# A change to a kernel

A Trainium2 kernel in Tile. Each change is traced through the code before it is run; then its result is given, and at the end why.

## The inputs

From the reference program:

~~~python
kernel_name = 'mk_gnn_resnorm_d1_gnn_r8_99b27d'
_drawn_inputs = setup_inputs
def setup_inputs(seed: int=0):
    np.random.seed(seed)
    _w = jnp.asarray
    def _rec_inputs():
        import jax
        import jax.numpy as jnp
        _gk = jax.random.key(seed)
        x = -0.0003713 + 1 * jax.random.normal(jax.random.fold_in(_gk, 1), (6250, 128), jnp.float32)
        _s = jax.random.randint(jax.random.fold_in(_gk, 2), (100000,), 0, 6250, jnp.int32)
        _d = jax.random.randint(jax.random.fold_in(_gk, 3), (100000,), 0, 6250, jnp.int32)
        _loop = jnp.arange(6250, dtype=jnp.int32)
        src = jnp.concatenate([_s, _d, _loop])
        dst = jnp.concatenate([_d, _s, _loop])
        _o = jnp.argsort(dst, stable=True)
        src = src[_o]
        dst = dst[_o]
        edge_attr_128 = 5.93493e-05 + 1.00006 * jax.random.normal(jax.random.fold_in(_gk, 11), (206250, 128), jnp.float32)
        return (x, src, dst, edge_attr_128)
    x, src, dst, edge_attr_128 = _rec_inputs()
    def _L0_gnn_setup():
        import jax, jax.numpy as jnp
        import numpy as np
        N_NODES = 12500
        N_EDGES = 75000
        HIDDEN = 128
        key = jax.random.key(seed)
        ks = jax.random.split(key, 12)
        s = 0.05
        x = jax.random.normal(ks[0], (N_NODES, HIDDEN), dtype=jnp.float32)
        edge_index = jax.random.randint(ks[1], (2, N_EDGES), 0, N_NODES, dtype=jnp.int64)
        edge_features = jax.random.normal(ks[2], (N_EDGES, HIDDEN), dtype=jnp.float32)
        global_feat = jax.random.normal(ks[3], (1, HIDDEN), dtype=jnp.float32)
        W_c = jax.random.normal(ks[4], (3 * HIDDEN, HIDDEN), dtype=jnp.float32) * s
        b_c = jnp.zeros((HIDDEN,), dtype=jnp.float32)
        W1 = jax.random.normal(ks[5], (HIDDEN, HIDDEN), dtype=jnp.float32) * s
        b1 = jnp.zeros((HIDDEN,), dtype=jnp.float32)
        W2 = jax.random.normal(ks[6], (HIDDEN, HIDDEN), dtype=jnp.float32) * s
        b2 = jnp.zeros((HIDDEN,), dtype=jnp.float32)
        W3 = jax.random.normal(ks[7], (HIDDEN, HIDDEN), dtype=jnp.float32) * s
        b3 = jnp.zeros((HIDDEN,), dtype=jnp.float32)
        return {'x': x, 'edge_index': edge_index, 'edge_features': edge_features, 'global_feat': global_feat, 'W_c': W_c, 'b_c': b_c, 'W1': W1, 'b1': b1, 'W2': W2, 'b2': b2, 'W3': W3, 'b3': b3}
    _L0_gnn_all = _L0_gnn_setup()
    _L0_gnn_in = {k: v for k, v in _L0_gnn_all.items() if k in ('global_feat', 'W_c', 'b_c', 'W1', 'b1', 'W2', 'b2', 'W3', 'b3')}
    del _L0_gnn_all
    return {'x': x, 'src': src, 'dst': dst, 'edge_attr_128': edge_attr_128, 'L0_gnn_global_feat': _L0_gnn_in['global_feat'], 'L0_gnn_W_c': _L0_gnn_in['W_c'], 'L0_gnn_b_c': _L0_gnn_in['b_c'], 'L0_gnn_W1': _L0_gnn_in['W1'], 'L0_gnn_b1': _L0_gnn_in['b1'], 'L0_gnn_W2': _L0_gnn_in['W2'], 'L0_gnn_b2': _L0_gnn_in['b2'], 'L0_gnn_W3': _L0_gnn_in['W3'], 'L0_gnn_b3': _L0_gnn_in['b3']}
def setup_inputs(seed=0):
    import zlib
    import numpy as np
    out = dict(_drawn_inputs(seed))
    spreads = {'L0_gnn_b_c': (0.0, 0.8),
     'L0_gnn_b1': (0.0, 0.8),
     'L0_gnn_b2': (0.0, 0.303),
     'L0_gnn_b3': (0.0, 0.1)}
    factors = {}
    for name, (base, spread) in spreads.items():
        noise = np.random.default_rng([zlib.crc32(name.encode()), seed]).standard_normal(out[name].shape)
        drawn = base * np.exp(spread * noise) if base else spread * noise
        out[name] = jnp.asarray(drawn.astype(out[name].dtype))
    for name, factor in factors.items():
        out[name] = (out[name] * factor).astype(out[name].dtype)
    return out
~~~

## The kernel

This version passes the check below.

~~~python
from contextlib import ExitStack
import concourse.bass as bass
import concourse.tile as tile
from concourse import mybir
from concourse._compat import with_exitstack
F32 = mybir.dt.float32
BF16 = mybir.dt.bfloat16
I32 = mybir.dt.int32
U8 = mybir.dt.uint8
AF = mybir.ActivationFunctionType
ALU = mybir.AluOpType
DVE = mybir.EngineType.DVE
PSUM = bass.MemoryType.PSUM
P = 128
BL = 2 * P
LOAD_COLS = 10
EPS = 1e-5
GROUPS = ((40, 1), (120, 2), (200, 4), (240, 4), (240, 4), (240, 4), (212, 4), (140, 2), (88, 2),
          (44, 1))
CHUNK_ROWS = 1024
PLACES = 3
DIRECT = 48
SET = 12
WIDE = 512
QUAD = 2
FILL = 4
POS_COLS = 20
PART_COLS = 60
AHEAD = (0.75, 0.95, 0.9, 0.75)
LEAD = 3
TABLES = 6
NO_SYNC = mybir.DependencyInfo(mybir.DependencyClass.NoSync, mybir.DependencyReason.SCHED_ONLY)
@with_exitstack
def kernel_body(
    ctx: ExitStack,
    tc: tile.TileContext,
    x: bass.AP,
    src: bass.AP,
    edge_attr: bass.AP,
    global_feat: bass.AP,
    w_c: bass.AP,
    b_c: bass.AP,
    w1: bass.AP,
    b1: bass.AP,
    w2: bass.AP,
    b2: bass.AP,
    w3: bass.AP,
    b3: bass.AP,
    out: bass.AP,
):
    nc = tc.nc
    N, D = x.shape
    E = edge_attr.shape[0]
    assert D == P and E >= P
    NB = N // BL + 1
    T, R = divmod(E, P)
    TC = T + (R > 0)
    W = D + 1
    groups = []
    ND = min(DIRECT, T) // QUAD * QUAD
    c0 = ND
    for size, sub in GROUPS:
        c1 = min(TC, c0 + size)
        if c1 > c0:
            nsc = ((c1 - c0) * P + NB * (sub * P - 1)) // (sub * P)
            groups.append((c0, c1, sub, nsc))
        c0 = c1
    assert c0 == TC
    G = len(groups)
    assert all(nsc * sub * P <= 1 << 16 for _, _, sub, nsc in groups)
    NSC_MAX = max(g[3] for g in groups)
    C_MAX = max(g[1] - g[0] for g in groups)
    const = ctx.enter_context(tc.tile_pool(name="const", bufs=1))
    dram = ctx.enter_context(tc.tile_pool(name="dram", bufs=1, space=bass.MemoryType.DRAM))
    iota_f = const.tile([P, WIDE], F32, name="iota_f")
    nc.gpsimd.iota(iota_f, pattern=[[1, WIDE]], base=0, channel_multiplier=0,
                   allow_small_or_imprecise_dtypes=True)
    part_f = const.tile([P, 1], F32, name="part_f")
    nc.gpsimd.iota(part_f, pattern=[[0, 1]], base=0, channel_multiplier=1,
                   allow_small_or_imprecise_dtypes=True)
    ones = const.tile([P, P], F32, name="ones")
    nc.vector.memset(ones, 1.0)
    ones_h = const.tile([P, P], BF16, name="ones_h")
    nc.vector.memset(ones_h, 1.0)
    upto_h = const.tile([P, P], BF16, name="upto_h")
    nc.vector.tensor_scalar(upto_h, iota_f[:, :P], part_f, -1.0, op0=ALU.is_le, op1=ALU.mult)
    scale_h = const.tile([2, P], BF16, name="scale_h")
    nc.vector.memset(scale_h, 1.0)
    nc.vector.memset(scale_h[:1, :], 256.0)
    pick = const.tile([2, 2], F32, name="pick")
    nc.vector.tensor_scalar(pick, iota_f[:2, :2], part_f[:2], None, op0=ALU.is_equal)
    ident = const.tile([P, P], F32, name="ident")
    nc.vector.tensor_scalar(ident, iota_f[:, :P], part_f, None, op0=ALU.is_equal)
    sums_t = const.tile([P, NB * BL], F32, name="sums_t")
    c_bias = const.tile([P, 1], F32, name="c_bias")
    wc_sb = const.tile([P, 3, D], F32, name="wc_sb")
    w_sb = {n: const.tile([P, D], F32, name=f"{n}_sb") for n in ("w1", "w2", "w3")}
    cols = const.tile([P, 4], F32, name="cols")
    b3_row = const.tile([1, D], F32, name="b3_row")
    z_x = const.tile([P, N], F32, name="z_x")
    fold = const.tile([P, 2, D], F32, name="fold")
    z_bias = const.tile([P, 1], F32, name="z_bias")
    neg_b2 = const.tile([P, 1], F32, name="neg_b2")
    b3_all = const.tile([P, D], F32, name="b3_all")
    rows_of = [nsc * sub * P for _, _, sub, nsc in groups]
    places = [dram.tile([max(rows_of[i::PLACES]), W], F32, name=f"place{i}")
              for i in range(min(G, PLACES))]
    place_of = [g % PLACES for g in range(G)]
    filled_to = [0] * len(places)
    put = {"last": None, "todo": []}
    def put_dma(engine, out, in_):
        ins = engine.dma_start(out, in_).ins
        if put["last"] is not None:
            tc.add_manual_dep(ins, put["last"].name, NO_SYNC, reason="one order of all transfers")
        put["last"] = ins
    def rows_dma(out, in_):
        for _ in range(2):
            if put["todo"]:
                put["todo"].pop(0)()
        put_dma(nc.sync, out, in_)
    def sync_dma(out, in_):
        put_dma(nc.sync, out, in_)
    def node_rows_of(pool, n0, n, bufs=2):
        t = pool.tile([P, 4, D], F32, name="x_sb", bufs=bufs)
        if n // P:
            sync_dma(t[:, :n // P, :],
                             x[n0:n0 + n // P * P, :].rearrange("(b p) d -> p b d", p=P))
        if n % P:
            sync_dma(t[:n % P, n // P, :], x[n0 + n // P * P:n0 + n, :])
        return t
    with ExitStack() as phase:
        keep = phase.enter_context(tc.tile_pool(name="keep", bufs=1))
        per = phase.enter_context(tc.tile_pool(name="per", bufs=2))
        hots_p = phase.enter_context(tc.tile_pool(name="in_block", bufs=4))
        rows_p = phase.enter_context(tc.tile_pool(name="rows", bufs=LEAD + 2))
        chunks_p = phase.enter_context(tc.tile_pool(name="chunks", bufs=4))
        direct_p = phase.enter_context(tc.tile_pool(name="direct", bufs=1))
        hots = phase.enter_context(tc.tile_pool(name="hots", bufs=2))
        ps = phase.enter_context(tc.tile_pool(name="ps", bufs=1, space=PSUM))
        iota_ps = ps.tile([P, BL], F32, name="iota_ps")
        nc.vector.tensor_copy(iota_ps, iota_f[:, :BL])
        src_i = keep.tile([P, TC], I32, name="src_i")
        block = keep.tile([P, TC], BF16, name="block")
        low = keep.tile([P, TC], F32, name="low")
        chunk_i = keep.tile([NB, NSC_MAX], F32, name="chunk_i")
        fill = keep.tile([P, FILL * W], F32, name="fill")
        def whole_nodes(c0, c1):
            n = c1 - c0
            part = src_i[:, c0:c1]
            node = per.tile([P, C_MAX], F32, name="node", bufs=1)[:, :n]
            wrap = per.tile([P, C_MAX], F32, name="wrap", bufs=1)[:, :n]
            nc.vector.tensor_copy(node, part)
            nc.vector.tensor_scalar(wrap, node, 0.0, float(N), op0=ALU.is_lt, op1=ALU.mult)
            nc.vector.tensor_add(node, node, wrap)
            nc.vector.tensor_scalar(node, node, -1.0, float(N), op0=ALU.max, op1=ALU.min)
            nc.vector.tensor_scalar(wrap, node, 0.0, float(N + 1), op0=ALU.is_lt, op1=ALU.mult)
            nc.vector.tensor_add(part, node, wrap)
            return part, node, wrap
        def node_codes(c0, c1):
            n = c1 - c0
            part, node, wrap = whole_nodes(c0, c1)
            part_i = wrap.bitcast(I32)
            nc.vector.tensor_scalar(part_i, part, BL.bit_length() - 1, None, op0=ALU.arith_shift_right)
            nc.vector.tensor_copy(block[:, c0:c1], part_i)
            if R and c1 == TC:
                none = keep.tile([P, 1], F32, name="none")
                nc.vector.tensor_scalar(none, part_f, R - 0.5, 128.0, op0=ALU.is_gt, op1=ALU.mult)
                nc.vector.tensor_add(block[:, T:TC], block[:, T:TC], none)
            low_i = node.bitcast(I32)
            nc.vector.tensor_scalar(low_i, part, BL - 1, None, op0=ALU.bitwise_and)
            nc.vector.tensor_copy(low[:, c0:c1], low_i)
            for g, (a, b, _, _) in enumerate(groups):
                a, b = max(a, c0), min(b, c1)
                if a < b:
                    nc.vector.tensor_scalar(low[:, a:b], low[:, a:b], float(1 + BL * g), None,
                                            op0=ALU.add)
        def fill_rows(g):
            if g >= G:
                return []
            place = place_of[g]
            r0, r1 = filled_to[place], max(filled_to[place], rows_of[g])
            filled_to[place] = r1
            def one(r):
                k = min(FILL, (r1 - r) // P)
                sync_dma(
                    places[place][r:r + P * k, :].rearrange("(p k) c -> p (k c)", p=P),
                    fill[:, :k * W])
            return [lambda r=r: one(r) for r in range(r0, r1, P * FILL)]
        offs_of, pos_of = {}, {}
        def positions(g):
            c0, c1, sub, nsc = groups[g]
            sc = sub * P
            steps = []
            parts = [(a, min(c1, a + PART_COLS)) for a in range(c0, c1, PART_COLS)]
            in_block, so_far, got = {}, {}, {}
            pos = per.tile([P, C_MAX], I32, name="pos")
            pos_of[g] = pos
            def by_col(t):
                return t[:, :NB * POS_COLS].rearrange("p (b g) -> p b g", b=NB)
            def count(k):
                a, b = parts[k]
                n = b - a
                flat = hots_p.tile([P, NB * PART_COLS], BF16, name="ib")[:, :NB * n]
                ib = flat.rearrange("p (b g) -> p b g", b=NB)
                in_block[k] = flat, ib
                nc.vector.tensor_tensor(
                    ib, block[:, a:b].unsqueeze(1).to_broadcast([P, NB, n]),
                    iota_ps[:, :NB].unsqueeze(2).to_broadcast([P, NB, n]), op=ALU.is_equal)
            def count2(k):
                if k == 0:
                    small = ps.tile([P, 4, P], F32, name="small", bufs=2)
                    got["sum"] = by_col(small.rearrange("p a b -> p (a b)"))
                n = parts[k][1] - parts[k][0]
                for j0 in range(0, n, POS_COLS):
                    j1 = min(n, j0 + POS_COLS)
                    nc.tensor.matmul(
                        got["sum"][:, :, :j1 - j0], ones_h, in_block[k][1][:, :, j0:j1],
                        start=(k == 0 and j0 == 0), stop=(k == len(parts) - 1 and j1 == n))
            def totals():
                wide = min(POS_COLS, c1 - c0)
                size_f = per.tile([P, NB], F32, name="size_f")
                size_i = per.tile([P, NB], I32, name="size_i")
                size = per.tile([P, NB], F32, name="size")
                end = per.tile([P, NB], F32, name="end")
                start = per.tile([P, NB], I32, name="start")
                half = per.tile([2, 2, NB], I32, name="half")
                low_f = per.tile([2, NB], F32, name="low_f")
                begin = per.tile([2, NB], BF16, name="begin")
                nc.vector.tensor_reduce(
                    size_f, got.pop("sum")[:, :, :wide],
                    axis=mybir.AxisListType.X, op=ALU.add)
                nc.vector.tensor_scalar(size_i, size_f, float(sc - 1), None, op0=ALU.add)
                nc.vector.tensor_scalar(size_i, size_i, sc.bit_length() - 1, None,
                                        op0=ALU.arith_shift_right)
                nc.vector.tensor_copy(size, size_i)
                nc.vector.tensor_tensor_scan(end, ones[:, :NB], size, 0.0,
                                             op0=ALU.mult, op1=ALU.add)
                nc.vector.tensor_sub(size, end, size)
                nc.vector.tensor_scalar(start, size, float(sc), None, op0=ALU.mult)
                nc.vector.tensor_scalar(half[:, 0], start[:2], 8, None, op0=ALU.arith_shift_right)
                nc.vector.tensor_scalar(half[:, 1], start[:2], 255, None, op0=ALU.bitwise_and)
                nc.vector.tensor_scalar(low_f, half[:, 1], pick[:, 1:2], None, op0=ALU.mult)
                nc.vector.scalar_tensor_tensor(begin, half[:, 0], pick[:, 0:1], low_f,
                                               op0=ALU.mult, op1=ALU.add)
                got["end"], got["begin"] = end, begin
            def scan(k):
                n = parts[k][1] - parts[k][0]
                t = per.tile([P, NB * PART_COLS], BF16, name="so_far")[:, :NB * n]
                so_far[k] = t.rearrange("p (b g) -> p b g", b=NB)
                last = per.tile([P, NB + 1], BF16, name="last")
                more = per.tile([P, NB], BF16, name="more")
                with nc.allow_low_precision("whole numbers up to 256"):
                    nc.vector.tensor_tensor_scan(
                        t, iota_ps[:, 1:2].to_broadcast([P, NB * n]), in_block[k][0], 0.0,
                        op0=ALU.mult, op1=ALU.add)
                    nc.vector.memset(last[:, :1], 0.0)
                    nc.vector.tensor_copy(last[:, 1:], so_far[k][:, :, n - 1])
                    if k:
                        nc.vector.tensor_sub(more, got["past"], last[:, :NB])
                    else:
                        nc.vector.tensor_scalar(more, last[:, :NB], -1.0, None, op0=ALU.mult)
                    got["more", k] = more
                    if k + 1 < len(parts):
                        got["past"] = per.tile([P, NB], BF16, name="past")
                        nc.vector.tensor_add(got["past"], more, last[:, 1:])
            def place(k, j0, j1):
                m = j1 - j0
                pr = by_col(ps.tile([P, 512], F32, name="pr", bufs=2))[:, :, :m]
                nc.tensor.matmul(pr, upto_h, in_block[k][1][:, :, j0:j1], start=True, stop=False)
                nc.tensor.matmul(pr, ones_h, so_far[k][:, :, j0:j1], start=False, stop=False)
                nc.tensor.matmul(
                    pr, ones_h, got["more", k].unsqueeze(2).to_broadcast([P, NB, m]),
                    start=False, stop=False)
                nc.tensor.matmul(pr, scale_h,
                                 got["begin"].unsqueeze(2).to_broadcast([2, NB, m]),
                                 start=False, stop=True)
                got[k, j0] = pr
            def place2(k, j0, j1):
                a = parts[k][0]
                m = j1 - j0
                at = by_col(per.tile([P, 512], F32, name="at", bufs=1))[:, :, :m]
                nc.vector.tensor_mul(at, got.pop((k, j0)), in_block[k][1][:, :, j0:j1])
                with nc.allow_low_precision("whole numbers below 2^24"):
                    nc.vector.tensor_reduce(
                        pos[:, a - c0 + j0:a - c0 + j1], at.rearrange("p b g -> p g b"),
                        axis=mybir.AxisListType.X, op=ALU.add)
            def chunk_map():
                small = ps.tile([P, 4, P], F32, name="small", bufs=2)
                end_t = per.tile([NB, 1], F32, name="end_t")
                nc.tensor.transpose(small[:NB, 0, :], got["end"], ident)
                nc.vector.tensor_copy(end_t, small[:NB, 0, :1])
                ended = per.tile([NB, NSC_MAX], F32, name="ended")
                nc.vector.tensor_scalar(ended[:, :nsc], chunk_i[:, :nsc], end_t, None,
                                        op0=ALU.is_ge)
                offs = per.tile([1, NSC_MAX], I32, name="offs", bufs=3)
                offs_of[g] = offs
                flat = ps.tile([P, 4, P], F32, name="small", bufs=2).rearrange("p a b -> p (a b)")
                nc.tensor.matmul(flat[:1, :nsc], ones[:NB, :1], ended[:, :nsc],
                                 start=True, stop=True)
                nc.vector.tensor_scalar(offs[:, :nsc], flat[:1, :nsc], float(NB - 1), float(BL),
                                        op0=ALU.min, op1=ALU.mult)
            for k in range(len(parts)):
                steps.append(lambda k=k: count(k))
                if k:
                    steps.append(lambda k=k: count2(k - 1))
            steps.append(lambda: count2(len(parts) - 1))
            steps.append(totals)
            todo = []
            steps.append(lambda: scan(0))
            for k, (a, b) in enumerate(parts):
                for j0 in range(0, b - a, POS_COLS):
                    j1 = min(b - a, j0 + POS_COLS)
                    if j1 == b - a and k + 1 < len(parts):
                        steps.append(lambda k=k: scan(k + 1))
                    steps.append(lambda k=k, j0=j0, j1=j1: place(k, j0, j1))
                    todo.append(lambda k=k, j0=j0, j1=j1: place2(k, j0, j1))
                    if len(todo) > 1:
                        steps.append(todo.pop(0))
            steps += todo
            steps.append(chunk_map)
            return steps
        def reduce_steps(g):
            c0, c1, sub, nsc = groups[g]
            per_load = min(8, CHUNK_ROWS // (sub * P))
            src_rows = places[place_of[g]]
            loads = [(s, min(per_load, nsc - s)) for s in range(0, nsc, per_load)]
            chunks, hot_of = {}, {}
            def load(i):
                s, k = loads[i]
                t = chunks_p.tile([P, CHUNK_ROWS // P, W], F32, name="chunks")
                chunks[i] = t
                sync_dma(
                    t[:, :k * sub].rearrange("p (s j) c -> p s (j c)", j=sub),
                    src_rows[s * sub * P:(s + k) * sub * P, :].rearrange(
                        "(s p j) c -> p s (j c)", p=P, j=sub))
            def match(i):
                s, k = loads[i]
                m = k * sub
                hot = hots.tile([P, CHUNK_ROWS // P, BL], F32, name="hot")
                hot_of[i] = hot
                nc.vector.scalar_tensor_tensor(
                    hot[:, :m], chunks[i][:, :m, D:W].to_broadcast([P, m, BL]),
                    float(1 + BL * g), iota_ps.unsqueeze(1).to_broadcast([P, m, BL]),
                    op0=ALU.subtract, op1=ALU.is_equal)
            def total(i):
                s0, k = loads[i]
                _, at = nc.values_load_multi_w_load_instructions(
                    offs_of[g][:, s0:s0 + k], engines=[DVE], min_val=0, max_val=(NB - 1) * BL,
                    skip_runtime_bounds_check_because="it is held under the last block")
                t, hot = chunks.pop(i), hot_of.pop(i)
                for q in range(0, k, 2):
                    part = ps.tile([P, 2, BL], F32, name="part", bufs=2)
                    for s in range(q, min(k, q + 2)):
                        for j in range(sub):
                            nc.tensor.matmul(part[:, s - q, :], t[:, s * sub + j, :D],
                                             hot[:, s * sub + j],
                                             start=(j == 0), stop=(j == sub - 1))
                    for s in range(q, min(k, q + 2)):
                        here = sums_t[:, bass.ds(at[s], BL)]
                        nc.vector.tensor_add(here, here, part[:, s - q, :])
            steps = []
            n = len(loads)
            for i in range(min(2, n)):
                steps.append(lambda i=i: load(i))
            for i in range(n + 1):
                def one(i=i):
                    if i + 2 < n:
                        load(i + 2)
                    if i < n:
                        match(i)
                    if i:
                        total(i - 1)
                steps.append(one)
            return steps
        def node_rows():
            steps = []
            def flat():
                return ps.tile([P, 4, P], F32, name="small", bufs=2)
            def combine():
                turn = per.tile([P, 2, D], F32, name="turn", bufs=1)
                small = flat()
                nc.tensor.matmul(small[:, 0, :1], wc_sb[:, 2, :], cols[:, 3:4],
                                 start=True, stop=True)
                nc.vector.tensor_add(c_bias, small[:, 0, :1], cols[:, 0:1])
                small = flat()
                for k in range(2):
                    nc.tensor.transpose(small[:, k, :], wc_sb[:, k, :], ident)
                nc.vector.tensor_copy(turn, small[:, :2, :])
                small = flat()
                for k in range(2):
                    nc.tensor.matmul(small[:, k, :], turn[:, k, :], w_sb["w1"],
                                     start=True, stop=True)
                nc.vector.tensor_copy(fold, small[:, :2, :])
            def biases():
                small = flat()
                nc.tensor.matmul(small[:, 0, :1], w_sb["w1"], c_bias, start=True, stop=True)
                nc.vector.tensor_add(z_bias, small[:, 0, :1], cols[:, 1:2])
                nc.vector.tensor_scalar(neg_b2, cols[:, 2:3], -1.0, None, op0=ALU.mult)
                b2_all = per.tile([P, P], F32, name="b2_all", bufs=1)
                nc.vector.tensor_scalar(b2_all, ones, cols[:, 2:3], None, op0=ALU.mult)
                small = flat()
                nc.tensor.matmul(small[:, 0, :], ones[:1, :], b3_row, start=True, stop=False)
                nc.tensor.matmul(small[:, 0, :], b2_all, w_sb["w3"], start=False, stop=True)
                nc.vector.tensor_copy(b3_all, small[:, 0, :])
            x_ts = {}
            def turn(b0):
                n0, n1 = b0 * P, min(N, (b0 + 4) * P)
                x_sb = node_rows_of(per, n0, n1 - n0)
                turned = flat()
                for b in range(b0, -(-n1 // P)):
                    r = min(P, N - b * P)
                    nc.tensor.transpose(turned[:, b - b0, :r], x_sb[:r, b - b0, :], ident[:r, :r])
                x_ts[b0] = per.tile([P, 4 * P], F32, name="x_t")
                nc.vector.tensor_copy(x_ts[b0][:, :n1 - n0],
                                      turned.rearrange("p b n -> p (b n)")[:, :n1 - n0])
            def first(b0):
                n0, n1 = b0 * P, min(N, (b0 + 4) * P)
                z_ps = flat().rearrange("p b n -> p (b n)")
                nc.tensor.matmul(z_ps[:, :n1 - n0], fold[:, 0, :], x_ts.pop(b0)[:, :n1 - n0],
                                 start=True, stop=True)
                nc.vector.tensor_scalar(z_x[:, n0:n1], z_ps[:, :n1 - n0], z_bias, None,
                                        op0=ALU.add)
            steps += [combine, biases]
            for b0 in range(0, -(-N // P), 4):
                steps.append(lambda b0=b0: turn(b0))
                steps.append(lambda b0=b0: first(b0))
            return steps
        def direct_steps():
            steps = []
            if not ND:
                return steps
            NW = -(-NB * BL // WIDE)
            less = keep.tile([P, NW, ND], F32, name="less")
            rows_in, hot_of, sum_of = {}, {}, {}
            def begin():
                first = keep.tile([P, NW], F32, name="first")
                nc.gpsimd.iota(first, pattern=[[WIDE, NW]], base=0, channel_multiplier=0,
                               allow_small_or_imprecise_dtypes=True)
                part, node, _ = whole_nodes(0, ND)
                nc.vector.tensor_copy(node, part)
                nc.vector.tensor_tensor(
                    less, node.unsqueeze(1).to_broadcast([P, NW, ND]),
                    first.unsqueeze(2).to_broadcast([P, NW, ND]), op=ALU.subtract)
            def load(c):
                n = min(SET, ND - c)
                rows_in[c] = direct_p.tile([P, SET, D], F32, name="direct_rows", bufs=2)
                sync_dma(rows_in[c][:, :n],
                         edge_attr[:P * T, :].rearrange("(p t) d -> p t d", p=P)[:, c:c + n, :])
            def compare(c, w, q):
                n = min(WIDE, NB * BL - w * WIDE)
                hot = direct_p.tile([P, QUAD, WIDE], F32, name="direct_hot", bufs=3)
                hot_of[c, w, q] = hot
                for j in range(QUAD):
                    nc.scalar.activation(hot[:, j, :n], iota_f[:, :n], AF.Abs,
                                         bias=less[:, w, c + q + j:c + q + j + 1], scale=-1.0)
                nc.scalar.activation(hot[:, :, :n], hot[:, :, :n], AF.Relu, bias=ones[:, :1],
                                     scale=-1.0)
            def add(c, w, q):
                n = min(WIDE, NB * BL - w * WIDE)
                k = min(SET, ND - c)
                hot = hot_of.pop((c, w, q))
                if q == 0:
                    sum_of[c, w] = ps.tile([P, WIDE], F32, name="direct_sum", bufs=1)
                for j in range(QUAD):
                    nc.tensor.matmul(sum_of[c, w][:, :n], rows_in[c][:, q + j, :], hot[:, j, :n],
                                     start=(q + j == 0), stop=(q + j == k - 1))
                if q + QUAD == k:
                    here = sums_t[:, w * WIDE:w * WIDE + n]
                    nc.vector.tensor_add(here, here, sum_of.pop((c, w))[:, :n])
            jobs = [(c, w, q) for c in range(0, ND, SET) for w in range(NW)
                    for q in range(0, min(SET, ND - c), QUAD)]
            steps += [begin, lambda: load(0)]
            for i in range(len(jobs) + 2):
                def one(i=i):
                    if i < len(jobs):
                        c, w, q = jobs[i]
                        if (w, q) == (NW // 2, 0) and c + SET < ND:
                            load(c + SET)
                        compare(*jobs[i])
                    if i > 1:
                        add(*jobs[i - 2])
                steps.append(one)
            return steps
        pieces = []
        for g, (a, b, _, _) in enumerate(groups):
            for c in range(a, min(b, T), LOAD_COLS):
                pieces.append((g, c, min(LOAD_COLS, min(b, T) - c), P))
            if R and b == TC:
                pieces.append((g, T, 1, R))
        rows_at = {}
        def load_rows(i):
            if i >= len(pieces):
                return
            g, c, k, r = pieces[i]
            rows = rows_p.tile([P, LOAD_COLS, W], F32, name="rows")
            rows_at[i] = rows
            if r == P:
                rows_dma(
                    rows[:, :k, :D],
                    edge_attr[:P * T, :].rearrange("(p t) d -> p t d", p=P)[:, c:c + k, :])
            else:
                rows_dma(rows[:r, 0, :D], edge_attr[P * T:, :])
        def code_rows(i):
            if i >= len(pieces):
                return
            g, c, k, r = pieces[i]
            nc.scalar.copy(rows_at[i][:r, :k, D:W], low[:r, c:c + k].unsqueeze(2))
        def scatter_rows(i):
            g, c, k, r = pieces[i]
            rows = rows_at.pop(i)
            dst = places[place_of[g]][:rows_of[g], :]
            for j in range(k):
                at = pos_of[g][:r, c - groups[g][0] + j:c - groups[g][0] + j + 1]
                s = nc.gpsimd.indirect_dma_start(
                    out=dst, out_offset=bass.IndirectOffsetOnAxis(ap=at, axis=0),
                    in_=rows[:r, j, :], in_offset=None)
                tc.declare_no_dep(s.ins, group="scatter",
                                  reason="no two edges of a group have one position")
                tc.add_to_no_dep_group("scatter", s.ins)
        ET = mybir.EngineType
        with tc.manual_schedule(engines={ET.PE, ET.DVE, ET.Activation, ET.SP}):
            nc.scalar.add_instruction(mybir.InstLoadActFuncSet(
                name=nc.get_next_instruction_name(), act_func_set_id=TABLES))
            if R:
                nc.vector.memset(src_i[:, T:TC], 0)
            nc.vector.memset(fill, -1.0)
            c1 = groups[0][1]
            by_part = src[:P * T].rearrange("(p t) -> p t", p=P)
            put_dma(nc.scalar, src_i[:, ND:c1], by_part[:, ND:c1])
            put["todo"] = fill_rows(0)
            sync_dma(src_i[:, c1:T], by_part[:, c1:])
            if ND:
                sync_dma(src_i[:, :ND], by_part[:, :ND])
            if R:
                sync_dma(src_i[:R, T:TC], src[P * T:].rearrange("(p o) -> p o", o=1))
            nc.gpsimd.iota(chunk_i, pattern=[[1, NSC_MAX]], base=0, channel_multiplier=0,
                           allow_small_or_imprecise_dtypes=True)
            nc.gpsimd.memset(sums_t, 0.0)
            for i in range(LEAD):
                load_rows(i)
            while put["todo"]:
                put["todo"].pop(0)()
            node_codes(ND, c1)
            for i in range(LEAD - 1):
                code_rows(i)
            for step in positions(0):
                step()
            sync_dma(wc_sb, w_c.rearrange("(k p) d -> p k d", p=P))
            for name, w in (("w1", w1), ("w2", w2), ("w3", w3)):
                sync_dma(w_sb[name], w)
            for i, v in enumerate((b_c, b1, b2, global_feat.rearrange("o d -> (o d)"))):
                sync_dma(cols[:, i:i + 1], v.rearrange("(p o) -> p o", o=1))
            sync_dma(b3_row, b3.rearrange("(o d) -> o d", o=1))
            direct = direct_steps()
            left = [0.0] * G
            for g in range(1, G - 3):
                left[g] = max(0.0, groups[g][1] - groups[g][0]
                              - groups[g - 1][3] * groups[g - 1][2] / 3 - (26 if g == 3 else 0))
            direct_at = 0.0
            i = 0
            for g in range(G):
                mine = [q for q in range(len(pieces)) if pieces[q][0] == g]
                prep = []
                if g + 1 < G:
                    prep = [lambda g=g: node_codes(*groups[g + 1][:2])] + positions(g + 1)
                sums = reduce_steps(g - 1) if g else []
                other = node_rows() if g == min(3, G - 1) else []
                filled = fill_rows(g + 1)
                done = [0, 0, 0, 0]
                for q in mine:
                    load_rows(i + LEAD)
                    code_rows(i + LEAD - 1)
                    scatter_rows(i)
                    i += 1
                    now = []
                    for w, todo in enumerate((prep, sums, other, filled)):
                        share = min(1.0, (q - mine[0] + 1) / (AHEAD[w] * len(mine)))
                        upto = int(round(len(todo) * share))
                        now.append(todo[done[w]:upto])
                        done[w] = upto
                    if left[g]:
                        k = int(direct_at + 0.5)
                        direct_at += len(direct) * left[g] / sum(left) / len(mine)
                        now.append(direct[k:int(direct_at + 0.5)])
                    for _, _, step in sorted(
                            (((k + 0.5) / len(part), w, step) for w, part in enumerate(now)
                             for k, step in enumerate(part)), key=lambda t: t[:2]):
                        step()
            for step in reduce_steps(G - 1):
                step()
    work = ctx.enter_context(tc.tile_pool(name="work", bufs=1))
    ps = ctx.enter_context(tc.tile_pool(name="ps_mlp", bufs=1, space=PSUM))
    tiles = [(n0, min(4 * P, N - n0)) for n0 in range(0, N, 4 * P)]
    order = tiles[-1:] + tiles[:-1]
    parts = [order[:4]] + [order[i:i + 3] for i in range(4, len(order) - 3, 3)]
    parts += [order[len(parts) * 3 + 1:-1], order[-1:]]
    h1, h2, sub_z, x_of = {}, {}, {}, {}
    def blocks(w):
        return [(lo, hi, r) for lo, hi, r in ((0, w // P, P), (w // P, -(-w // P), w % P))
                if lo < hi]
    def z_of(layer, n0, w):
        z = ps.tile([P, 4 * P], F32, name="z_ps", bufs=6)
        if layer == 1:
            nc.tensor.matmul(z[:, :w], ident, z_x[:, n0:n0 + w], start=True, stop=False)
            nc.tensor.matmul(z[:, :w], fold[:, 1, :], sums_t[:, n0:n0 + w],
                             start=False, stop=True)
        else:
            nc.tensor.matmul(z[:, :w], w_sb["w2"], h1.pop(n0)[:, :w], start=True, stop=True)
        sub_z[layer, n0] = [z]
    def decay(layer, n0, w):
        away = work.tile([P, 4 * P], F32, name="away", bufs=6)
        bias = cols[:, 2:3] if layer == 2 else 0.0
        nc.scalar.activation(away[:, :w], sub_z[layer, n0][0][:, :w], AF.Abs, bias=bias)
        nc.scalar.activation(away[:, :w], away[:, :w], AF.Exp, scale=-1.0)
        sub_z[layer, n0].append(away)
    def log1p(layer, n0, w):
        away = sub_z[layer, n0][1]
        nc.scalar.activation(away[:, :w], away[:, :w], AF.Ln, bias=ones[:, :1])
    def softplus(layer, n0, w):
        z, away = sub_z.pop((layer, n0))
        h = work.tile([P, 4 * P], F32, name=f"h{layer}", bufs=4)
        least = neg_b2 if layer == 2 else 0.0
        nc.vector.scalar_tensor_tensor(h[:, :w], z[:, :w], least, away[:, :w],
                                       op0=ALU.max, op1=ALU.add)
        (h1 if layer == 1 else h2)[n0] = h
    def open_part(part):
        mv = work.tile([P, 16, nc.vector.BN_AGGR_DIM], F32, name="mv", bufs=2)
        stats = work.tile([P, 16, nc.vector.BN_STATS_DIM], F32, name="stats", bufs=2)
        return {"mv": mv, "stats": stats, "at": 0, "done": []}
    def last_layer(now, n0, w):
        mv, stats, at = now["mv"], now["stats"], now["at"]
        y_ps = ps.tile([P, 4, D], F32, name="y_ps", bufs=2)
        h = h2.pop(n0)
        for q0 in range(0, w, P):
            r = min(P, w - q0)
            nc.tensor.matmul(y_ps[:r, q0 // P, :], h[:, q0:q0 + r], w_sb["w3"],
                             start=True, stop=True)
        y = work.tile([P, 4, D], F32, name="y", bufs=8)
        for lo, hi, r in blocks(w):
            nc.vector.tensor_add(y[:r, lo:hi, :], y_ps[:r, lo:hi, :],
                                 x_of[n0][:r, lo:hi, :])
            for q in range(lo, hi):
                nc.vector.bn_stats(stats[:r, at + q, :], y[:r, q, :])
            if r < P:
                nc.vector.memset(mv[r // 32 * 32:, at + lo:at + hi, :], 1.0)
            for q in range(lo, hi):
                nc.vector.bn_aggr(mv[:r, at + q, :], stats[:r, at + q, :])
        now["done"].append((n0, w, y, at))
        now["at"] += -(-w // P)
    def norm(now, last):
        mv, nb = now["mv"], now["at"]
        rs = work.tile([P, 3, 16], F32, name="rs", bufs=2)
        v, g, t = (rs[:, k, :nb] for k in range(3))
        nc.vector.tensor_scalar(v, mv[:, :nb, 1], EPS, None, op0=ALU.add)
        nc.vector.tensor_scalar(t.bitcast(I32), v.bitcast(I32), 1, None,
                                op0=ALU.arith_shift_right)
        nc.vector.tensor_scalar(g.bitcast(I32), t.bitcast(I32), -1.0, float(0x5F3759DF),
                                op0=ALU.mult, op1=ALU.add)
        for _ in range(3):
            nc.vector.tensor_mul(t, g, g)
            nc.vector.scalar_tensor_tensor(t, t, -0.5, v, op0=ALU.mult, op1=ALU.mult)
            nc.vector.scalar_tensor_tensor(g, t, 1.5, g, op0=ALU.add, op1=ALU.mult)
        engine = nc.vector if last else nc.gpsimd
        for n0, w, y, at in now["done"]:
            for lo, hi, r in blocks(w):
                for q in range(lo, hi):
                    engine.tensor_scalar(y[:r, q, :], y[:r, q, :], mv[:r, at + q, 0:1],
                                         rs[:r, 1, at + q:at + q + 1],
                                         op0=ALU.subtract, op1=ALU.mult)
                m0 = n0 + lo * P
                sync_dma(
                    out[m0:m0 + (hi - lo) * r, :].rearrange("(b p) d -> p b d", p=r),
                    y[:r, lo:hi, :])
    for n0, w in order:
        x_of[n0] = node_rows_of(work, n0, w, bufs=len(tiles))
        for lo, hi, r in blocks(w):
            nc.gpsimd.tensor_tensor(
                x_of[n0][:r, lo:hi, :], x_of[n0][:r, lo:hi, :],
                b3_all[:r].unsqueeze(1).to_broadcast([r, hi - lo, D]), op=ALU.add)
    with tc.manual_schedule(engines={ET.PE, ET.DVE, ET.Activation, ET.SP}):
        part_of = {t: k for k, part in enumerate(parts) for t in part}
        now = None
        z_of(1, *order[0])
        for step in range(len(order) + 2):
            first, second, third = (order[k] if 0 <= k < len(order) else None
                                    for k in (step, step - 1, step - 2))
            if step + 1 < len(order):
                z_of(1, *order[step + 1])
            if second:
                z_of(2, *second)
            for layer, tile_ in ((1, first), (2, second)):
                if tile_:
                    decay(layer, *tile_)
                    log1p(layer, *tile_)
                    softplus(layer, *tile_)
            if third:
                k = part_of[third]
                if third == parts[k][0]:
                    now = open_part(parts[k])
                last_layer(now, *third)
                if third == parts[k][-1]:
                    norm(now, k == len(parts) - 1)
_PRE = "L0_gnn_"
_INS = ["x", "src", "edge_attr_128"] + [
    _PRE + n for n in ("global_feat", "W_c", "b_c", "W1", "b1", "W2", "b2", "W3", "b3")]
def kernel(**inputs):
    import numpy as np
    import concourse.bacc as bacc
    from concourse.bass_utils import run_bass_kernel_spmd
    nc = bacc.Bacc("TRN2", target_bir_lowering=False, num_devices=1)
    arrays, args = {}, []
    for name in _INS:
        a = np.ascontiguousarray(inputs[name])
        arrays[f"in_{name}"] = a
        args.append(nc.dram_tensor(f"in_{name}", a.shape, mybir.dt.from_np(a.dtype),
                                   kind="ExternalInput").ap())
    args.append(nc.dram_tensor("out_0", inputs["x"].shape, F32, kind="ExternalOutput").ap())
    with tile.TileContext(nc) as tc:
        kernel_body(tc, *args)
    r = run_bass_kernel_spmd(nc, [arrays], core_ids=[0])
    return r.results[0]["out_0"]
~~~

## The check

Each version is built for the chip and then run in the instruction-level simulator with its race detector on. The run must end, and the outputs must be finite and agree with the reference within bounds. A version can fail by a data race, a semaphore race, a deadlock, NaN or inf, wrong values, a read of memory that it has not written, or a refusal by the build. The simulator fills memory that was never written with NaN and refuses most reads of bytes that still belong to an earlier tile. Tile gives a tile its slot at its first write; tiles of one tag take their slots in the order in which the code first writes them, while other ready work may be reordered; a deadlock over slots is found when the kernel is built.

## Change 1, to the kernel above

~~~diff
--- before.py
+++ after.py
@@ -27,6 +27,7 @@
 POS_COLS = 20
 PART_COLS = 60
 AHEAD = (0.75, 0.95, 0.9, 0.75)
+SUMS = 3
 LEAD = 3
 TABLES = 6
 NO_SYNC = mybir.DependencyInfo(mybir.DependencyClass.NoSync, mybir.DependencyReason.SCHED_ONLY)
@@ -133,15 +134,15 @@
         per = phase.enter_context(tc.tile_pool(name="per", bufs=2))
         hots_p = phase.enter_context(tc.tile_pool(name="in_block", bufs=4))
         rows_p = phase.enter_context(tc.tile_pool(name="rows", bufs=LEAD + 2))
-        chunks_p = phase.enter_context(tc.tile_pool(name="chunks", bufs=4))
+        chunks_p = phase.enter_context(tc.tile_pool(name="chunks", bufs=5))
         direct_p = phase.enter_context(tc.tile_pool(name="direct", bufs=1))
-        hots = phase.enter_context(tc.tile_pool(name="hots", bufs=2))
+        hots = phase.enter_context(tc.tile_pool(name="hots", bufs=3))
         ps = phase.enter_context(tc.tile_pool(name="ps", bufs=1, space=PSUM))
         iota_ps = ps.tile([P, BL], F32, name="iota_ps")
         nc.vector.tensor_copy(iota_ps, iota_f[:, :BL])
         src_i = keep.tile([P, TC], I32, name="src_i")
         block = keep.tile([P, TC], BF16, name="block")
-        low = keep.tile([P, TC], F32, name="low")
+        low = src_i.bitcast(F32)
         chunk_i = keep.tile([NB, NSC_MAX], F32, name="chunk_i")
         fill = keep.tile([P, FILL * W], F32, name="fill")
         def whole_nodes(c0, c1):
@@ -265,7 +266,8 @@
                         nc.vector.tensor_add(got["past"], more, last[:, 1:])
             def place(k, j0, j1):
                 m = j1 - j0
-                pr = by_col(ps.tile([P, 512], F32, name="pr", bufs=2))[:, :, :m]
+                pr = by_col(ps.tile([P, 4, P], F32, name="small", bufs=2)
+                            .rearrange("p a b -> p (a b)"))[:, :, :m]
                 nc.tensor.matmul(pr, upto_h, in_block[k][1][:, :, j0:j1], start=True, stop=False)
                 nc.tensor.matmul(pr, ones_h, so_far[k][:, :, j0:j1], start=False, stop=False)
                 nc.tensor.matmul(
@@ -342,35 +344,51 @@
                     hot[:, :m], chunks[i][:, :m, D:W].to_broadcast([P, m, BL]),
                     float(1 + BL * g), iota_ps.unsqueeze(1).to_broadcast([P, m, BL]),
                     op0=ALU.subtract, op1=ALU.is_equal)
-            def total(i):
+            at_of = {}
+            pending = []
+            def product(i, q):
+                k = loads[i][1]
+                t, hot = chunks[i], hot_of[i]
+                part = ps.tile([P, 2, BL], F32, name="part", bufs=SUMS)
+                for s in range(q, min(k, q + 2)):
+                    for j in range(sub):
+                        nc.tensor.matmul(part[:, s - q, :], t[:, s * sub + j, :D],
+                                         hot[:, s * sub + j],
+                                         start=(j == 0), stop=(j == sub - 1))
+                if q + 2 >= k:
+                    del chunks[i], hot_of[i]
+                pending.append((i, q, part))
+            def add():
+                i, q, part = pending.pop(0)
                 s0, k = loads[i]
-                _, at = nc.values_load_multi_w_load_instructions(
-                    offs_of[g][:, s0:s0 + k], engines=[DVE], min_val=0, max_val=(NB - 1) * BL,
-                    skip_runtime_bounds_check_because="it is held under the last block")
-                t, hot = chunks.pop(i), hot_of.pop(i)
-                for q in range(0, k, 2):
-                    part = ps.tile([P, 2, BL], F32, name="part", bufs=2)
-                    for s in range(q, min(k, q + 2)):
-                        for j in range(sub):
-                            nc.tensor.matmul(part[:, s - q, :], t[:, s * sub + j, :D],
-                                             hot[:, s * sub + j],
-                                             start=(j == 0), stop=(j == sub - 1))
-                    for s in range(q, min(k, q + 2)):
-                        here = sums_t[:, bass.ds(at[s], BL)]
-                        nc.vector.tensor_add(here, here, part[:, s - q, :])
+                if q == 0:
+                    _, at_of[i] = nc.values_load_multi_w_load_instructions(
+                        offs_of[g][:, s0:s0 + k], engines=[DVE], min_val=0,
+                        max_val=(NB - 1) * BL,
+                        skip_runtime_bounds_check_because="it is held under the last block")
+                for s in range(q, min(k, q + 2)):
+                    here = sums_t[:, bass.ds(at_of[i][s], BL)]
+                    nc.vector.tensor_add(here, here, part[:, s - q, :])
+                if q + 2 >= k:
+                    del at_of[i]
             steps = []
             n = len(loads)
-            for i in range(min(2, n)):
+            for i in range(min(3, n)):
                 steps.append(lambda i=i: load(i))
-            for i in range(n + 1):
+            for i in range(n):
                 def one(i=i):
-                    if i + 2 < n:
-                        load(i + 2)
-                    if i < n:
-                        match(i)
-                    if i:
-                        total(i - 1)
+                    if i + 3 < n:
+                        load(i + 3)
+                    match(i)
+                    for q in range(0, loads[i][1], 2):
+                        product(i, q)
+                        while len(pending) > SUMS - 1:
+                            add()
                 steps.append(one)
+            def end():
+                while pending:
+                    add()
+            steps.append(end)
             return steps
         def node_rows():
             steps = []
@@ -448,7 +466,7 @@
                          edge_attr[:P * T, :].rearrange("(p t) d -> p t d", p=P)[:, c:c + n, :])
             def compare(c, w, q):
                 n = min(WIDE, NB * BL - w * WIDE)
-                hot = direct_p.tile([P, QUAD, WIDE], F32, name="direct_hot", bufs=3)
+                hot = direct_p.tile([P, QUAD, WIDE], F32, name="direct_hot", bufs=4)
                 hot_of[c, w, q] = hot
                 for j in range(QUAD):
                     nc.scalar.activation(hot[:, j, :n], iota_f[:, :n], AF.Abs,
@@ -460,7 +478,7 @@
                 k = min(SET, ND - c)
                 hot = hot_of.pop((c, w, q))
                 if q == 0:
-                    sum_of[c, w] = ps.tile([P, WIDE], F32, name="direct_sum", bufs=1)
+                    sum_of[c, w] = ps.tile([P, WIDE], F32, name="direct_sum", bufs=2)
                 for j in range(QUAD):
                     nc.tensor.matmul(sum_of[c, w][:, :n], rows_in[c][:, q + j, :], hot[:, j, :n],
                                      start=(q + j == 0), stop=(q + j == k - 1))
~~~

### Trace

1. The diff, in order.
- `SUMS = 3` is a new constant.
- Pool `chunks` goes from 4 to 5 buffers, and `hots` from 2 to 3.
- `low` becomes `src_i.bitcast(F32)` and its own tile goes.
- `place` takes its PSUM tile from tag `small` (2 buffers) and tag `pr` disappears.
- `total` is split into `product` and `add` with a queue `pending`; `part` gets 3 buffers; loads run three ahead; a last step `end` is added.
- `direct_hot` goes from 3 to 4 buffers, and `direct_sum` from 1 to 2.

2. PSUM banks. N = 6250 gives NB = 25. Before, `iota_ps` took 1, `small` 2, `pr` 2, `part` 2 and `direct_sum` 1, which is 8. After, it is 1 + 2 + 3 + 2 = 8. The PSUM page of the Trainium skill gives 8 banks of 2 KiB, and every tile here is at most 2 KiB per partition. It fits.

3. SBUF. The growth is 4128 + 8192 + 4096 − 6448 = 9968 bytes, so a total is due.
- T = 1611, R = 42, TC = 1612, NSC_MAX = 94 (140 columns at sub 2).
- `const`: mainly `sums_t` 25600, `z_x` 25000, `iota_f` 2048, weights 3072; in all 59600.
- `keep`: 6448 + 3224 + 376 + 2064 + 4 + 2496 + 52 = 14664.
- `per`: 25508, mainly `so_far` 6000, `x_sb` 4096, `x_t` 4096, `at` 2048, `pos` 1920.
- `in_block` 12000, `rows` 25800, `chunks` 20640, `hots` 24576, direct rows 12288, `direct_hot` 16384.
- Sum 211460. Rounding each tile to 32 bytes adds about 1020, giving 212480.
The SBUF page gives about 208 KiB usable. The sum fits with only a few hundred bytes left, a thin margin that leaves some doubt over small builder allocations.

4. The alias `low`. Does anything read `src_i` as node numbers after `low` has overwritten them? `node_codes(c0, c1)` computes `part`, reads it for the shift and for `bitwise_and` into `low_i` (the bytes of `node`), and only then runs `nc.vector.tensor_copy(low[:, c0:c1], low_i)`. Each column range is coded once, from ND = 48 upward. `begin` calls `whole_nodes(0, ND)`, columns 0 to 47, which `low` never writes. The source DMAs precede the reads through the tile's dependencies. `positions` reads `block`, not `src_i`.
Does `code_rows` reach a column before it is coded? Group 0 has 4 pieces; piece 4 is coded at q = 2, while `node_codes` of group 1 is issued at q = 0. Closed.

5. `product` and `add`. With SUMS = 3, the third product makes `pending` 3, then one `add` leaves 2, so the fourth product finds one `part` slot released earlier in DVE order. At most 3 are open. `chunks` holds loads i to i+3, four of five. `hot_of` is deleted after the last product of its load, when all matmuls have been issued. `at_of[i]` is loaded at q = 0 and deleted at the last q, in queue order. `end` drains the rest. `offs` with 3 buffers holds groups g−1, g and g+1. Closed.

6. `direct_hot` and `direct_sum`: more buffers over the same order; no lifetime grows. Closed.

7. The `small` tag. Who holds one, and for how long?
- `count2(0)` takes one and `totals` releases it.
- `place` now takes one, released by the DVE `tensor_mul` in `place2`.
- `chunk_map`, `combine`, `biases`, `turn` and `first` take some and release them within their own step.
The steps come as p0, p1, q0, scan, p2, q1, p3, q2 and so on (p = `place`, q = `place2`), because of `if len(todo) > 1`. Between p(n) and q(n−1), both slots are held. Within `positions` alone, two suffice: `totals` precedes p0 and `chunk_map` follows the last q. Does another user of `small` fall in such a gap?

8. Other users in the interleaving. `other = node_rows() if g == min(3, G - 1)`, so it is group 3, with 240 columns and 24 pieces. `prep` is `node_codes` plus `positions(4)`.
- Group 4 has 4 parts of 60. The steps are: 0 node_codes, 1 to 8 counts, 9 totals, 10 scan(0), 11 p0, 12 p1, 13 q0, 14 scan(1), 15 p2, 16 q1, and on to 38 chunk_map. That is 39 steps.
- `node_rows` has combine, biases and 13 pairs of turn and first, 28 steps. Index 6 is `turn(8)` and index 7 is `first(8)`.
The bound at piece t is round(39·t/18) for `prep` and round(28·t/21.6) for `other`.
- t = 5: 10.83 gives 11; 6.48 gives 6.
- t = 6: 13; 7.78 gives 8.
- t = 7: 15.17 gives 15; 9.07 gives 9.

9. Batch t = 6. `prep[11:13]` is p0 and p1, with keys 0.25 and 0.75. `other[6:8]` is `turn(8)` and `first(8)`, with keys 0.25 and 0.75. Ties go by w, so the order is p0, `turn(8)`, p1, `first(8)`. q0 is index 13, in batch t = 7.
At `turn(8)` only p0 is open, so the second slot serves it and its `tensor_copy` frees that slot. p1 takes that slot. At `first(8)`, p0 and p1 are both unread. Its `z_ps = flat()` is a third `small`.

10. Does that close by reordering? The matmul into `z_ps` needs a slot released by q0, the first reader of p0. In `first(8)`, the DVE line `nc.vector.tensor_scalar(z_x[:, n0:n1], z_ps...` waits for that matmul. q0's `tensor_mul` on `got.pop((k, j0))` stands after that line on DVE. The loop runs under `tc.manual_schedule(engines={ET.PE, ET.DVE, ...})`, which takes the order of PE and DVE from the code. So PE waits for q0, q0 stands behind the `tensor_scalar` on DVE, and that waits for PE: a cycle. Before the change, p0 and p1 sat in `pr`, so `first(8)` found a free `small`. The batch counts are fixed integers, so no timing avoids it.

11. Earlier groups have no `node_rows`, so group 3, piece 6 is where it is first met. Later gaps of the same kind need no further count.

12. Weighing. The alias, the queue of sums and the bank count hold; SBUF is close but sums below the limit. The slot cycle over `small` is certain from the printed order, provided that `manual_schedule` keeps DVE order as its use implies, and the build should find it. The forecast is a deadlock over the slots of `small`; a refusal for SBUF space is a lesser possibility.

Verdict before the run: it deadlocks (chance of passing: 7 in 100).

### Result

The version deadlocked.

~~~text
DeadlockException: Deadlock detected!
Tile direct_hot_4352 (needed by I-4353, InstActivation from kernel.py::472) is waiting for a slot of tag 'direct_hot' (without tag= or offset=, a tile's tag is its name) of pool 'direct' (bufs=4); all of that tag's slots are held by direct_hot_4132, direct_hot_4208, direct_hot_4244, direct_hot_4307.
Tile small_4240 (needed by I-4241, InstMatmult from kernel.py::437) is waiting for a slot of tag 'small' (without tag= or offset=, a tile's tag is its name) of pool 'ps' (bufs=2); all of that tag's slots are held by small_4173, small_4215.
Tile chunks_4403 (needed by I-4404, InstDMACopy from kernel.py::113) is waiting for a slot of tag 'chunks' (without tag= or offset=, a tile's tag is its name) of pool 'chunks' (bufs=5); all of that tag's slots are held by chunks_4112, chunks_4178, chunks_4220, chunks_4286, chunks_4331.
If the tiles on a line above must be live at the same time, raise bufs= for their tag or give some of them another tag.
  line 736, in kernel: with tile.TileContext(nc) as tc:
~~~

## Trying a fix

Steps 7 to 10 found it: `small_4240`, needed by the matmul at line 437 in `first`, waits behind `small_4173` and `small_4215`, likely p0 and p1. The `direct_hot` and `chunks` lines follow from it. One repair is to leave one slot free between steps; reading each `place` before the next keeps the bank plan.

~~~diff
--- before.py
+++ after.py
@@ -317,5 +317,5 @@
                     steps.append(lambda k=k, j0=j0, j1=j1: place(k, j0, j1))
                     todo.append(lambda k=k, j0=j0, j1=j1: place2(k, j0, j1))
-                    if len(todo) > 1:
+                    if todo:
                         steps.append(todo.pop(0))
             steps += todo
~~~

Each `place2` step now follows its `place`, so `positions` holds at most one `small` between steps. Every step of `node_rows`, and `chunk_map`, needs one at a time, which the second slot serves. The step count stays 39 and PSUM stays at 8 banks. `part`, `chunks`, `hot` and `direct_hot` are each released by work issued before the next claim. The remaining risks are SBUF, only a few hundred bytes under the limit by step 3, and the alias `low`, whose dependencies should hold. Chance of passing: 88 in 100.

The patched version passed the check.

The run confirms that with `if todo:` the orderings of `small` no longer form a cycle, and that SBUF and the alias `low` pass; the patched version was not run on a chip. The patch cures the fault for the check. It gives up the delay by which each `place2` stood behind the next `place`. A third `small` buffer, paid for with the second `direct_sum`, would likely serve too, but no run tested it.

## Why change 1 failed

Under a fixed order of the engines, a claim for a slot closes only if the release that it needs does not stand, on its own engine, behind work that waits for the claim, directly or through another engine. The code (`manual_schedule`) gives the order and the message gives the slot count. Before the change, the separate `pr` slots protected these lines: two open `place` tiles took nothing from `small`.

On a chip. The build stops while the instructions are being ordered, so no program exists and nothing reaches a chip.

The trace in hindsight. Steps 7 to 10 decided it, and they hold when recounted: 39 prep steps, 28 `other` steps, and the bounds 11, 13, 15 and 6, 8, 9. Step 10 rests on `manual_schedule` keeping code order, which the result supports. The SBUF doubt of step 3 is settled by the patched version, which leaves the same pools and passes. Bank count, the `low` alias and the `pending` queue are likewise unchanged in it. Whether later pieces of the failing version would also meet the cycle was not run.

To carry over. When a tile whose reader comes a step or more later moves onto a tag shared with interleaved work under a fixed schedule, list every user of that tag between its write and its last read and compare with bufs, computing the actual interleaving.
